# A change to a kernel

A Trainium2 kernel in Tile. Each change is traced through the code before it is run; then its result is given, and at the end why.

## The reference

~~~python
import numpy as np
import jax
import jax.numpy as jnp
def _softmax(x, axis=-1):
    return jax.nn.softmax(x, axis=axis)
def _gelu(x):
    return jax.nn.gelu(x, approximate=True)
def _silu(x):
    return jax.nn.silu(x)
def _sigmoid(x):
    return jax.nn.sigmoid(x)
def _layernorm(x, axis=-1, eps=1e-05):
    m = jnp.mean(x, axis=axis, keepdims=True)
    v = jnp.var(x, axis=axis, keepdims=True)
    return (x - m) / jnp.sqrt(v + eps)
def _scatter_add(tgt, idx, src, axis=0):
    return tgt.at[idx].add(src)
def _segment_sum(src, seg, n):
    return jax.ops.segment_sum(src, seg, n)
kernel_name = 'mk_xattn_seq_d1_seqx_r4_bc1146'
def setup_inputs(seed: int=0):
    np.random.seed(seed)
    _w = jnp.asarray
    def _rec_inputs():
        import jax
        import jax.numpy as jnp
        _rk = jax.random.key(seed)
        x = -0.0003929 + 0.9999 * jax.random.normal(jax.random.fold_in(_rk, 1), (32, 112, 512), jnp.float32)
        _lenS = 112 - jax.random.randint(jax.random.fold_in(_rk, 7), (32,), 0, max(1, 112 // 4) + 1, jnp.int32)
        _lenS2 = 375 - jax.random.randint(jax.random.fold_in(_rk, 8), (32,), 0, max(1, 375 // 4) + 1, jnp.int32)
        _ctx_2048P = jax.random.normal(jax.random.fold_in(_rk, 11), (32, 16, 512), jnp.float32)
        _ctx_2048c = jax.random.dirichlet(jax.random.fold_in(_rk, 511), 0.3 * jnp.ones((16,), jnp.float32), (32, 375))
        _ctx_2048t = jnp.einsum('bsk,bkd->bsd', _ctx_2048c, _ctx_2048P)
        _ctx_2048t = _ctx_2048t * jax.lax.rsqrt(jnp.mean(jnp.square(_ctx_2048t)) + 1e-12) * 0.953939
        ctx_2048 = -8.57375e-05 + 0.999917 * (_ctx_2048t + 0.3 * jax.random.normal(jax.random.fold_in(_rk, 611), (32, 375, 512), jnp.float32))
        _validS = jnp.arange(112)[None, :] < _lenS[:, None]
        _validS2 = jnp.arange(375)[None, :] < _lenS2[:, None]
        _causal = jnp.tril(jnp.ones((112, 112), dtype=bool))
        mask_BxS2_bf1 = jnp.ones((32, 375), dtype=bool)
        return (x, ctx_2048, mask_BxS2_bf1)
    x, ctx_2048, mask_BxS2_bf1 = _rec_inputs()
    def _L0_xattn_setup():
        import jax, jax.numpy as jnp
        import numpy as np
        HIDDEN = 512
        HEADS = 16
        HEAD_DIM = HIDDEN // HEADS
        LN_EPS = 1e-05
        GATE_INIT = 0.5
        def _layer_norm(x, gamma, beta):
            mu = jnp.mean(x, axis=-1, keepdims=True)
            var = jnp.mean(jnp.square(x - mu), axis=-1, keepdims=True)
            return (x - mu) * jax.lax.rsqrt(var + LN_EPS) * gamma + beta
        key = jax.random.key(seed)
        ks = jax.random.split(key, 8)
        B, T_TEXT, T_AUDIO = (4, 512, 375)
        s = 0.02
        return {'hidden_states': jax.random.normal(ks[0], (B, T_TEXT, HIDDEN), jnp.float32), 'audio_kv': jax.random.normal(ks[1], (B, T_AUDIO, HIDDEN), jnp.float32), 'audio_attention_mask': jnp.ones((B, T_AUDIO), dtype=bool), 'Wq': jax.random.normal(ks[2], (HIDDEN, HIDDEN), jnp.float32) * s, 'Wk': jax.random.normal(ks[3], (HIDDEN, HIDDEN), jnp.float32) * s, 'Wv': jax.random.normal(ks[4], (HIDDEN, HIDDEN), jnp.float32) * s, 'Wo': jax.random.normal(ks[5], (HIDDEN, HIDDEN), jnp.float32) * s, 'ln_gamma': jnp.ones((HIDDEN,), jnp.float32), 'ln_beta': jnp.zeros((HIDDEN,), jnp.float32), 'gate': jnp.array([GATE_INIT], jnp.float32)}
    _L0_xattn_all = _L0_xattn_setup()
    _L0_xattn_in = {k: v for k, v in _L0_xattn_all.items() if k in ('Wq', 'Wk', 'Wv', 'Wo', 'ln_gamma', 'ln_beta', 'gate')}
    del _L0_xattn_all
    return {'x': x, 'ctx_2048': ctx_2048, 'mask_BxS2_bf1': mask_BxS2_bf1, 'L0_xattn_Wq': _L0_xattn_in['Wq'], 'L0_xattn_Wk': _L0_xattn_in['Wk'], 'L0_xattn_Wv': _L0_xattn_in['Wv'], 'L0_xattn_Wo': _L0_xattn_in['Wo'], 'L0_xattn_ln_gamma': _L0_xattn_in['ln_gamma'], 'L0_xattn_ln_beta': _L0_xattn_in['ln_beta'], 'L0_xattn_gate': _L0_xattn_in['gate']}
def reference(x, ctx_2048, mask_BxS2_bf1, L0_xattn_Wq, L0_xattn_Wk, L0_xattn_Wv, L0_xattn_Wo, L0_xattn_ln_gamma, L0_xattn_ln_beta, L0_xattn_gate):
    import jax
    import jax.numpy as jnp
    def _L0_xattn_ref(hidden_states, audio_kv, audio_attention_mask, Wq, Wk, Wv, Wo, ln_gamma, ln_beta, gate):
        import jax, jax.numpy as jnp
        import numpy as np
        HIDDEN = 512
        HEADS = 16
        HEAD_DIM = HIDDEN // HEADS
        LN_EPS = 1e-05
        GATE_INIT = 0.5
        def _layer_norm(x, gamma, beta):
            mu = jnp.mean(x, axis=-1, keepdims=True)
            var = jnp.mean(jnp.square(x - mu), axis=-1, keepdims=True)
            return (x - mu) * jax.lax.rsqrt(var + LN_EPS) * gamma + beta
        B, Tt, D = hidden_states.shape
        Ta = audio_kv.shape[1]
        scale = HEAD_DIM ** (-0.5)
        a = _layer_norm(audio_kv, ln_gamma, ln_beta)
        Q = (hidden_states @ Wq.T).reshape(B, Tt, HEADS, HEAD_DIM).transpose(0, 2, 1, 3)
        K = (a @ Wk.T).reshape(B, Ta, HEADS, HEAD_DIM).transpose(0, 2, 1, 3)
        V = (a @ Wv.T).reshape(B, Ta, HEADS, HEAD_DIM).transpose(0, 2, 1, 3)
        scores = jnp.einsum('bhtd,bhsd->bhts', Q, K) * scale
        mask = audio_attention_mask[:, None, None, :]
        scores = jnp.where(mask, scores, jnp.float32(-jnp.inf))
        attn = jax.nn.softmax(scores, axis=-1)
        out = jnp.einsum('bhts,bhsd->bhtd', attn, V)
        out = out.transpose(0, 2, 1, 3).reshape(B, Tt, D)
        out = out @ Wo.T
        return hidden_states + jnp.tanh(gate) * out
    x = _L0_xattn_ref(x, ctx_2048, mask_BxS2_bf1, L0_xattn_Wq, L0_xattn_Wk, L0_xattn_Wv, L0_xattn_Wo, L0_xattn_ln_gamma, L0_xattn_ln_beta, L0_xattn_gate)
    return x
_drawn_inputs = setup_inputs
def setup_inputs(seed=0):
    import zlib
    import numpy as np
    out = dict(_drawn_inputs(seed))
    spreads = {'L0_xattn_ln_gamma': (1.0, 0.6), 'L0_xattn_ln_beta': (0.0, 0.8)}
    factors = {'L0_xattn_Wq': 8.0, 'L0_xattn_Wk': 8.0}
    for name, (base, spread) in spreads.items():
        noise = np.random.default_rng([zlib.crc32(name.encode()), seed]).standard_normal(out[name].shape)
        drawn = base * np.exp(spread * noise) if base else spread * noise
        out[name] = jnp.asarray(drawn.astype(out[name].dtype))
    for name, factor in factors.items():
        out[name] = (out[name] * factor).astype(out[name].dtype)
    return out
~~~

## The kernel

This version passes the check below.

~~~python
import heapq
import math
from contextlib import ExitStack
import concourse.bass as bass
import concourse.tile as tile
from concourse import mybir
from concourse.masks import make_identity
from concourse._compat import with_exitstack
F32 = mybir.dt.float32
F32R = mybir.dt.float32r
F16 = mybir.dt.float16
U32 = mybir.dt.uint32
AF = mybir.ActivationFunctionType
ALU = mybir.AluOpType
AX = mybir.AxisListType
PSUM = bass.MemoryType.PSUM
G = 4
H = 16
HD = 32
KT = 4
NC3 = 3
CP = 125
NAT = 9
CW = CP
NS = NC3 * CW
KP = NS + 3
VP = 2 * HD + 2
BIG = 32768.0
EXP_MASK = 0x7F800000
LOG_TOP = 12.0 * math.log(2.0)
EPS = 1e-5
SQRT_D = math.sqrt(512.0)
X_TOP = 4096.0
WQ_TOP = 32.0
WO_TOP = 4096.0
Q_DOWN = 1.0 / 8192.0
@with_exitstack
def xattn_kernel(
    ctx: ExitStack,
    tc: tile.TileContext,
    x: bass.AP,
    cx: bass.AP,
    mask: bass.AP,
    wq: bass.AP,
    wk: bass.AP,
    wv: bass.AP,
    wo: bass.AP,
    gamma: bass.AP,
    beta: bass.AP,
    gate: bass.AP,
    out: bass.AP,
):
    nc = tc.nc
    B, NQ, D = x.shape
    NG = B // G
    GQ = G * NQ
    AW = GQ + 16
    keep = ctx.enter_context(tc.tile_pool(name="keep", bufs=1))
    ps_pj = ctx.enter_context(tc.tile_pool(name="ps_pj", bufs=3, space=PSUM))
    ps_qk = ctx.enter_context(tc.tile_pool(name="ps_qk", bufs=2, space=PSUM))
    ps_mx = ctx.enter_context(tc.tile_pool(name="ps_mx", bufs=2, space=PSUM))
    ps_av = ctx.enter_context(tc.tile_pool(name="ps_av", bufs=1, space=PSUM))
    def kt(shape, dt, name):
        return keep.tile(shape, dt, name=name, tag=name)
    seq = [0]
    queue = []
    clock = [0.0]
    def put(pos, fn, *a):
        seq[0] += 1
        heapq.heappush(queue, (pos, seq[0], fn, a))
    def later(delay, fn, *a):
        put(clock[0] + delay, fn, *a)
    def drain():
        while queue:
            pos, _, fn, a = heapq.heappop(queue)
            clock[0] = pos
            fn(*a)
    def nm(s):
        seq[0] += 1
        return f"{s}_{seq[0]}"
    def bank():
        return ps_pj.tile([128, 512], F32, name=nm("pj"), tag="pj")
    ident = kt([128, 128], F32, "ident")
    wT = {}
    for w in "kvqo":
        wT[w] = (kt([128, KT, D], F16, f"w{w}h"), kt([128, KT, D], F16, f"w{w}l"))
    bk = kt([128, KT], F32, "bk")
    bv = kt([128, KT], F32, "bv")
    bvr = kt([128, D], F32, "bvr")
    qc = kt([128, 1], F32, "qc")
    x16 = tuple(kt([128, G * D], F16, f"x16{i}") for i in range(2))
    o16 = tuple(kt([128, D], F16, f"o16{i}") for i in range(2))
    tg = kt([128, 1], F32, "tg")
    mbias = kt([128, NC3, B], F32, "mbias")
    mrow = kt([B, KP], F16, "mrow")
    kst_all = kt([128, 2, H, KP], F16, "kst")
    qst_all = kt([128, 2, G, H, NQ], F16, "qst")
    vct_all = kt([128, 2, NC3, H, VP], F16, "vct")
    at_all = kt([128, 2, NAT, AW], F16, "at")
    kst = [kst_all[:, i] for i in range(2)]
    qst = [qst_all[:, i // G, i % G] for i in range(2 * G)]
    vct = [vct_all[:, i] for i in range(2)]
    ath = [at_all[:, 0, i] for i in range(NAT)]
    atl = [at_all[:, 1, i] for i in range(NAT)]
    xh = tuple(kt([128, NC3 * D], F16, f"xh{i}") for i in range(2))
    aT_all = kt([128, 2, 2, NC3, KT, 128], F16, "aT")
    aT = [[aT_all[:, b, i] for i in range(2)] for b in range(2)]
    khi = kt([128, KT, KP], F16, "khi")
    klo = kt([128, KT, KP], F16, "klo")
    x_pool = ctx.enter_context(tc.tile_pool(name="x_pool", bufs=1))
    cx_pool = ctx.enter_context(tc.tile_pool(name="cx_pool", bufs=2))
    def load_ctx(b):
        t = cx_pool.tile([128, NC3, D], F32, name=nm("cx"), tag="cx")
        src = cx[b].rearrange("(p c) f -> p c f", c=NC3)
        nc.sync.dma_start(out=t[0:112], in_=src[0:112])
        nc.sync.dma_start(out=t[112:CP], in_=src[112:CP])
        return t
    st = {}
    def load_next(b):
        st["cx", b] = load_ctx(b)
    w_pool = ctx.enter_context(tc.tile_pool(name="w_pool", bufs=2))
    xt_pool = ctx.enter_context(tc.tile_pool(name="xt_pool", bufs=1))
    q_pool = ctx.enter_context(tc.tile_pool(name="q_pool", bufs=2))
    mhalf = kt([128, NC3], F32, "mhalf")
    half = kt([128, KT], F32, "half")
    def ln(b, gap=1.2, lag=2.0, lo_eng=None, turn_at=16.8):
        lo_eng = lo_eng or nc.gpsimd
        t = st["cx", b]
        s6 = w_pool.tile([128, NC3, 6], F32, name=nm("s6"), tag="s6")
        mv = w_pool.tile([128, NC3, 2], F32, name=nm("mv"), tag="mv")
        rs = w_pool.tile([128, NC3], F32, name=nm("rs"), tag="rs")
        ve = w_pool.tile([128, NC3], F32, name=nm("ve"), tag="ve")
        def stats(c):
            ins = nc.vector.bn_stats(out=s6[:CP, c], in_=t[:CP, c])
            if b in (1, 2):
                tc.keep_in_program_order(ins)
            nc.vector.bn_aggr(out=mv[:CP, c], in_=s6[:CP, c])
        def rstd():
            nc.gpsimd.tensor_scalar(out=ve[:CP], in0=mv[:CP, :, 1], scalar1=EPS, scalar2=None, op0=ALU.add)
            nc.gpsimd.tensor_tensor(rs[:CP], ve[:CP], mhalf[:CP], op=ALU.pow)
        def norm(c):
            nc.vector.tensor_scalar(
                out=t[:CP, c],
                in0=t[:CP, c],
                scalar1=mv[:CP, c, 0:1],
                scalar2=rs[:CP, c : c + 1],
                op0=ALU.subtract,
                op1=ALU.mult,
            )
        def hi(c):
            nc.vector.tensor_copy(xh[0][:CP, D * c : D * c + D], t[:CP, c])
        def lo(c):
            lo_eng.tensor_tensor(
                xh[1][:CP, D * c : D * c + D], t[:CP, c], xh[0][:CP, D * c : D * c + D], op=ALU.subtract
            )
        def turn_over(i):
            nc.sync.dma_start(
                out=aT[b % 2][i].rearrange("p c k s -> p (c k) s"), in_=xh[i], transpose=True
            )
        for c in range(NC3):
            later(gap * c, stats, c)
            later(gap * (c + 3) + lag, norm, c)
            later(gap * (c + 3) + lag + 0.1, hi, c)
            later(gap * (c + 3) + lag + 0.2, lo, c)
        later(gap * 2 + 0.1, rstd)
        later(turn_at, turn_over, 0)
        later(turn_at + 1.6, turn_over, 1)
    def split3(p, lhs, rhs, data_left=True):
        pairs = ((0, 0), (0, 1), (1, 0)) if data_left else ((0, 0), (1, 0), (0, 1))
        fns = []
        for i, (a, b) in enumerate(pairs):
            for k in range(KT):
                first, last = i == 0 and k == 0, i == 2 and k == KT - 1
                fns.append((lhs(a, k), rhs(b, k), first, last))
        for l, r, f, s in fns:
            nc.tensor.matmul(p, l, r, start=f, stop=s)
    def k_proj(b, m):
        p = bank()
        a = aT[b % 2]
        split3(
            p[:, :NS].rearrange("p (c s) -> p c s", c=NC3),
            lambda i, k: wT["k"][i][:, k, 128 * m : 128 * m + 128],
            lambda i, k: a[i][:, :, k, 0:CP],
            data_left=False,
        )
        pv, hi, lo, bi = p[:, :NS], khi[:, m, 0:NS], klo[:, m, 0:NS], bk[:, m : m + 1]
        later(2.0, lambda: nc.scalar.activation(hi, pv, AF.Identity, bias=bi))
        later(
            2.8,
            lambda: nc.vector.scalar_tensor_tensor(
                out=lo, in0=pv, scalar=bi, in1=hi, op0=ALU.add, op1=ALU.subtract
            ),
        )
    def q_load(g):
        t = x_pool.tile([128, G, D], F32, name=nm("x"), tag="x")
        nc.sync.dma_start(out=t[:NQ], in_=x[G * g : G * g + G].rearrange("b q f -> q b f"))
        st["x", g] = t
    def over(t, off, n=KT):
        d = "a b c d e"[: 2 * len(t.shape) - 3]
        f = t.rearrange(f"p {d} -> p ({d})")
        return f[:, off : off + 2 * n * D].bitcast(F32).rearrange("p (m i) -> p m i", m=n)
    nat = {
        "k": over(qst_all, 0),
        "q": over(kst_all, H * KP),
        "v": over(vct_all, 2 * NC3 * H * VP - 2 * KT * D),
        "o": over(at_all, 0),
    }
    def load_perm(t, w):
        for j in range(4):
            nc.sync.dma_start(
                out=t[32 * j : 32 * j + 32],
                in_=w[128 * j : 128 * j + 128].rearrange("(m d) i -> d m i", d=HD),
            )
    def load_nat(t, w):
        nc.sync.dma_start(out=t, in_=w.rearrange("(m p) i -> p m i", p=128))
    def spread_max(dst, col):
        p = ps_av.tile([128, 512], F32, name=nm("sp"), tag="av")
        n = col.shape[0]
        nc.tensor.matmul(p[:, :n], col.broadcast_to([n, 128]), ident[:n, :n], start=True, stop=True)
        later(0.5, lambda: nc.vector.tensor_reduce(out=dst, in_=p[:, :n], axis=AX.X, op=ALU.max))
    def pow2(dst, src):
        nc.vector.tensor_scalar(
            out=dst.bitcast(U32), in0=src.bitcast(U32), scalar1=EXP_MASK, scalar2=None, op0=ALU.bitwise_and
        )
    def k_stack(b, j):
        t = kst[b % 2]
        if j == 0:
            nc.sync.dma_start(out=t[96:97], in_=mrow[b : b + 1].unsqueeze(1).broadcast_to([1, H, KP]))
        for r, s in ((0, khi), (64, khi), (32, klo)):
            nc.sync.dma_start(out=t[r : r + 32, 4 * j : 4 * j + 4], in_=s[32 * j : 32 * j + 32])
    def v_proj(b, c):
        p = bank()
        a = aT[b % 2]
        split3(
            p,
            lambda i, k: a[i][:, c, k],
            lambda i, k: wT["v"][i][:, k],
        )
        v = vct[b % 2]
        pv = p[:CP].rearrange("p (h d) -> p h d", h=H)
        hi, lo = v[:CP, c, :, 0:HD], v[:CP, c, :, HD + 1 : VP - 1]
        later(2.7, lambda: nc.scalar.copy(hi, pv))
        later(3.5, lambda: nc.vector.tensor_tensor(lo, pv, hi, op=ALU.subtract))
    def q_scale(g, lag=2.5, gap=0.9):
        t = st["x", g]
        ax = w_pool.tile([128, G + 1], F32, name=nm("ax"), tag="ax")
        d = w_pool.tile([128, 1], F32, name=nm("d"), tag="d")
        p2 = w_pool.tile([128, 1], F32, name=nm("p2"), tag="p2")
        sc = q_pool.tile([128, 1], F32, name=nm("sc"), tag="sc", bufs=3)
        st["sc", g] = sc
        xT = tuple(xt_pool.tile([128, G, KT, NQ], F16, name=nm("xT"), tag=f"xT{i}") for i in range(2))
        st["xT", g] = xT
        st["q", g] = tuple(q_pool.tile([128, G, KT, NQ], F16, name=nm("q"), tag=f"q{i}", bufs=1) for i in range(2))
        def top(i):
            nc.vector.tensor_reduce(
                out=ax[:NQ, i : i + 1], in_=t[:NQ, i], axis=AX.X, op=ALU.max, apply_absolute_value=True
            )
        def tops():
            nc.vector.tensor_reduce(out=ax[:NQ, G : G + 1], in_=ax[:NQ, 0:G], axis=AX.X, op=ALU.max)
            spread_max(d, ax[:NQ, G : G + 1])
        def fin():
            nc.vector.tensor_scalar(out=d, in0=d, scalar1=1e-30, scalar2=None, op0=ALU.max)
            pow2(p2, d)
            nc.vector.tensor_scalar(out=d, in0=p2, scalar1=1.0 / X_TOP, scalar2=None, op0=ALU.mult)
            nc.vector.reciprocal(d, d)
            nc.vector.tensor_scalar(out=sc, in0=p2, scalar1=qc, scalar2=None, op0=ALU.mult)
        def hi(i):
            nc.scalar.activation(x16[0][:NQ, D * i : D * i + D], t[:NQ, i], AF.Copy, scale=d[:NQ])
        def lo(i):
            nc.vector.scalar_tensor_tensor(
                out=x16[1][:NQ, D * i : D * i + D],
                in0=t[:NQ, i],
                scalar=d[:NQ],
                in1=x16[0][:NQ, D * i : D * i + D],
                op0=ALU.mult,
                op1=ALU.subtract,
            )
        def turn_over(i):
            nc.sync.dma_start(
                out=xT[i].rearrange("p b k q -> p (b k) q"), in_=x16[i][:NQ], transpose=True
            )
        for i in range(G):
            later(0.6 * i, top, i)
            later(lag + 1.6 + gap * i, hi, i)
            later(lag + 1.6 + gap * (i + 1), lo, i)
        later(lag, tops)
        later(lag + 0.9, fin)
        later(lag + 1.7 + 4 * gap, turn_over, 0)
        later(lag + 1.7 + 5 * gap, turn_over, 1)
    def q_proj(g, m):
        p = bank()
        xT = st["xT", g]
        pv = p[:, :GQ].rearrange("p (b q) -> p b q", b=G)
        split3(
            pv,
            lambda i, k: wT["q"][i][:, k, 128 * m : 128 * m + 128],
            lambda i, k: xT[i][:, :, k],
            data_left=False,
        )
        hi, lo = st["q", g]
        later(2.4, lambda: nc.scalar.activation(hi[:, :, m], pv, AF.Copy, scale=Q_DOWN))
        later(
            3.2,
            lambda: nc.vector.scalar_tensor_tensor(
                out=lo[:, :, m], in0=pv, scalar=Q_DOWN, in1=hi[:, :, m], op0=ALU.mult, op1=ALU.subtract
            ),
        )
    def q_stack(g, j, r):
        src = st["q", g][r == 64]
        t = qst_all[r : r + 32, g % 2, :, 4 * j : 4 * j + 4]
        nc.sync.dma_start(out=t, in_=src[32 * j : 32 * j + 32])
    def max_head(b, h):
        if h == 0:
            st["M", b] = w_pool.tile([128, H], F32, name=nm("M"), tag="M")
        p = ps_mx.tile([128, 512], F32, name=nm("mx"), tag="mx")
        nc.tensor.matmul(p[:NQ, :NS], qst[b % (2 * G)][:97, h], kst[b % 2][:97, h, 0:NS], start=True, stop=True)
        m = st["M", b][:NQ, h : h + 1]
        later(0.3, lambda: nc.vector.tensor_reduce(out=m, in_=p[:NQ, :NS], axis=AX.X, op=ALU.max))
    def max_rows(b):
        p = bank()
        nc.tensor.transpose(p[:H, :NQ], st["M", b][:NQ], ident[:NQ, :NQ])
        mm = w_pool.tile([H, 2, NQ], F16, name=nm("mm"), tag="mm")
        t = qst[b % (2 * G)]
        def rows():
            nc.vector.tensor_scalar(out=mm[:, 0], in0=p[:H, :NQ], scalar1=-1.0 / BIG, scalar2=None, op0=ALU.mult)
            nc.vector.scalar_tensor_tensor(
                out=mm[:, 1], in0=mm[:, 0], scalar=-BIG, in1=p[:H, :NQ], op0=ALU.mult, op1=ALU.subtract
            )
            for r in range(2):
                nc.sync.dma_start(out=t[97 + r : 98 + r], in_=mm[:, r])
        later(0.3, rows)
    def at_slot(b, g, c):
        return (3 * (4 * b + g) + c) % NAT
    def qk(b, g, c):
        p = ps_qk.tile([128, 512], F32, name=nm("qk"), tag="qk")
        k, q = kst[b % 2], qst[b % (2 * G)]
        for i in range(4):
            h = 4 * g + i
            nc.tensor.matmul(
                p[:, NQ * i : NQ * i + NQ], k[:99, h, CW * c : CW * c + 128], q[:99, h], start=True, stop=True
            )
        s = at_slot(b, g, c)
        e = e_pool.tile([128, D], F32, name=nm("e"), tag="e")
        sc = st["sc", b // G][:CP]
        bi = mbias[:CP, c, b : b + 1]
        hi, lo = ath[s][:CP, :GQ], atl[s][:CP, :GQ]
        later(0.3, lambda: nc.scalar.activation(e[:CP, :GQ], p[:CP, :GQ], AF.Exp, bias=bi, scale=sc))
        later(0.9, lambda: nc.scalar.copy(hi, e[:CP, :GQ]))
        later(1.7, lambda: nc.gpsimd.tensor_tensor(lo, e[:CP, :GQ], hi, op=ALU.subtract))
    def av(b, g):
        if g == 0:
            st["o", b] = o_pool.tile([128, H, HD], F32, name=nm("o"), tag="o")
        p = ps_av.tile([128, 512], F32, name=nm("av"), tag="av")
        p = p[:, : 4 * VP].rearrange("p (i v) -> p i v", i=4)
        v = vct[b % 2]
        for i in range(4):
            h = 4 * g + i
            for c in range(NC3):
                s = at_slot(b, g, c)
                nc.tensor.matmul(
                    p[:, i, 0 : VP - 1], ath[s][:CP, NQ * i : NQ * i + 128], v[:CP, c, h, 0 : VP - 1],
                    start=c == 0, stop=False, skip_group_check=True,
                )
            for c in range(NC3):
                s = at_slot(b, g, c)
                nc.tensor.matmul(
                    p[:, i, 0 : HD + 1], atl[s][:CP, NQ * i : NQ * i + 128], v[:CP, c, h, 0 : HD + 1],
                    start=False, stop=c == 2, skip_group_check=True,
                )
        t = w_pool.tile([128, 4, HD], F32, name=nm("t"), tag="t")
        u = w_pool.tile([128, 4, HD], F32, name=nm("u"), tag="u", bufs=1)
        r = w_pool.tile([128, 4, 1], F32, name=nm("r"), tag="r")
        o = st["o", b][:NQ, 4 * g : 4 * g + 4]
        def evac():
            nc.vector.reciprocal(r[:NQ], p[:NQ, :, HD : HD + 1])
            nc.vector.tensor_tensor(u[:NQ], p[:NQ, :, 0:HD], t[:NQ], op=ALU.add)
            nc.vector.tensor_tensor(o, u[:NQ], r[:NQ].broadcast_to([NQ, 4, HD]), op=ALU.mult)
        later(0.8, lambda: nc.scalar.copy(t[:NQ], p[:NQ, :, HD + 1 : VP - 1]))
        later(1.3, evac)
    def o_trans(b):
        xf = w_pool.tile([128, D], F32, name=nm("xf"), tag="xf")
        nc.sync.dma_start(out=xf[:NQ], in_=x[b])
        st["xf", b] = xf
        o = st["o", b].rearrange("p h d -> p (h d)")[:NQ]
        hi, lo = o16[0][:NQ], o16[1][:NQ]
        oT = tuple(o_pool.tile([128, KT, NQ], F16, name=nm("oT"), tag=f"oT{i}", bufs=2) for i in range(2))
        st["oT", b] = oT
        def turn_over(i):
            nc.sync.dma_start(out=oT[i], in_=(hi, lo)[i], transpose=True)
        nc.gpsimd.tensor_tensor(o, o, bvr[:NQ], op=ALU.add)
        later(0.6, lambda: nc.scalar.copy(hi, o))
        later(1.2, lambda: nc.vector.tensor_tensor(lo, o, hi, op=ALU.subtract))
        later(1.3, turn_over, 0)
        later(1.9, turn_over, 1)
    def o_proj(b):
        p = bank()
        oT = st["oT", b]
        split3(p[:NQ], lambda i, k: oT[i][:, k], lambda i, k: wT["o"][i][:, k])
        xf = st["xf", b]
        def fin():
            nc.vector.scalar_tensor_tensor(
                out=xf[:NQ], in0=p[:NQ], scalar=tg[:NQ], in1=xf[:NQ], op0=ALU.mult, op1=ALU.add
            )
            nc.sync.dma_start(out=out[b], in_=xf[:NQ])
        later(2.8, fin)
    e_pool = ctx.enter_context(tc.tile_pool(name="e_pool", bufs=3))
    with tc.tile_pool(name="prep", bufs=1) as prep:
        bb = over(at_all, 2 * KT * D, 1)[:, 0]
        g4 = prep.tile([2 * KT, 128], F32, name="g4")
        gT = prep.tile([128, 2 * KT], F32, name="gT")
        gmx = prep.tile([128, 1], F32, name="gmx")
        mk = prep.tile([B, CP * NC3], mybir.dt.uint8, name="mk")
        mf = prep.tile([B, NC3, CW], F32, name="mf")
        gt = prep.tile([128, 1], F32, name="gt")
        rbig = prep.tile([1, KP], F16, name="rbig")
        rone = prep.tile([1, KP], F16, name="rone")
        def small(name, n=KT):
            return prep.tile([128, n], F32, name=name)
        ss = {w: small(f"ss_{w}") for w in "kqv"}
        rn = {w: small(f"rn_{w}") for w in "kqv"}
        up = {w: small(f"up_{w}") for w in "kv"}
        dn = {w: small(f"dn_{w}") for w in "kv"}
        gm = small("gm", 1)
        bm = small("bm", 1)
        ones = small("ones", 1)
        sb = small("sb")
        dno = small("dno")
        dnq = small("dnq")
        rq = small("rq", 1)
        om = small("om", 2)
        bias = {"k": bk, "v": bv}
        def norm_a(w, m, sq):
            nc.scalar.activation(sq, nat[w][:, m], AF.Square, accum_out=ss[w][:, m : m + 1])
        def norm_v(w, m, sq):
            nc.vector.scalar_tensor_tensor(
                out=sq, in0=nat[w][:, m], scalar=1.0, in1=nat[w][:, m], op0=ALU.mult, op1=ALU.mult,
                accum_out=ss[w][:, m : m + 1],
            )
        def norms(w):
            nc.gpsimd.tensor_scalar(out=ss[w], in0=ss[w], scalar1=1e-30, scalar2=None, op0=ALU.max)
            nc.gpsimd.tensor_tensor(rn[w], ss[w], half, op=ALU.pow)
        def dot(w, m):
            t = e_pool.tile([128, D], F32, name=nm("dot"), tag="e")
            nc.gpsimd.tensor_tensor(t, nat[w][:, m], bb, op=ALU.mult)
            later(4.0, lambda: nc.scalar.activation(t, t, AF.Copy, accum_out=bias[w][:, m : m + 1]))
        def dot_v(w, m):
            nc.vector.scalar_tensor_tensor(
                out=sq[1], in0=nat[w][:, m], scalar=1.0, in1=bb, op0=ALU.mult, op1=ALU.mult,
                accum_out=bias[w][:, m : m + 1],
            )
        def factors(w):
            nc.vector.tensor_scalar(out=rn[w], in0=rn[w], scalar1=gmx, scalar2=1e-30, op0=ALU.mult, op1=ALU.max)
            pow2(dn[w], rn[w])
            nc.vector.tensor_scalar(out=dn[w], in0=dn[w], scalar1=1.0 / 1024.0, scalar2=None, op0=ALU.mult)
            nc.vector.reciprocal(up[w], dn[w])
        def scale_v(w, m, by):
            nc.vector.tensor_scalar(
                out=nat[w][:, m], in0=nat[w][:, m], scalar1=by[:, m : m + 1], scalar2=None, op0=ALU.mult
            )
        def scale_a(w, m, by):
            nc.scalar.activation(nat[w][:, m], nat[w][:, m], AF.Copy, scale=by[:, m : m + 1])
        def turn_raw(w, k, rows):
            hi, lo = wT[w][0][:, k], wT[w][1][:, k]
            p = bank()
            for m in range(KT):
                nc.tensor.transpose(p[:, 128 * m : 128 * m + 128], nat[w][:, m, 128 * k : 128 * k + 128], ident)
            s = rows[:, k : k + 1]
            t = e_pool.tile([128, D], F32, name=nm("raw"), tag="e")
            later(0.5, lambda: nc.scalar.activation(t, p, AF.Copy, scale=s))
            later(1.0, lambda: nc.scalar.activation(hi, p, AF.Copy, scale=s))
            later(1.6, lambda: nc.gpsimd.tensor_tensor(lo, t, hi, op=ALU.subtract))
        def turn(w, k, rows=None):
            hi, lo = wT[w][0][:, k], wT[w][1][:, k]
            p = bank()
            for m in range(KT):
                nc.tensor.transpose(p[:, 128 * m : 128 * m + 128], nat[w][:, m, 128 * k : 128 * k + 128], ident)
            if rows is None:
                later(0.5, lambda: nc.scalar.copy(hi, p))
                later(1.1, lambda: nc.vector.tensor_tensor(lo, p, hi, op=ALU.subtract))
            else:
                s = rows[:, k : k + 1]
                later(0.5, lambda: nc.scalar.activation(hi, p, AF.Copy, scale=s))
                later(
                    1.1,
                    lambda: nc.vector.scalar_tensor_tensor(
                        out=lo, in0=p, scalar=s, in1=hi, op0=ALU.mult, op1=ALU.subtract
                    ),
                )
        def gamma_cols():
            p = bank()
            nc.tensor.transpose(p[:, : 2 * KT], g4, ident[: 2 * KT, : 2 * KT])
            nc.vector.tensor_copy(gT, p[:, : 2 * KT])
            nc.vector.tensor_reduce(out=gm, in_=gT[:, :KT], axis=AX.X, op=ALU.max, apply_absolute_value=True)
            nc.vector.scalar_tensor_tensor(
                out=sb, in0=gT[:, KT:], scalar=1.0, in1=gT[:, KT:], op0=ALU.mult, op1=ALU.mult, accum_out=bm
            )
            q = bank()
            nc.tensor.matmul(q[:, :128], gm.broadcast_to([128, 128]), ident, start=True, stop=True)
            nc.tensor.matmul(q[:, 128:129], bm.broadcast_to([128, 128]), ones, start=True, stop=True)
            def total():
                nc.vector.tensor_reduce(out=gmx, in_=q[:, :128], axis=AX.X, op=ALU.max)
                nc.vector.tensor_scalar(out=bm, in0=q[:, 128:129], scalar1=1e-30, scalar2=None, op0=ALU.max)
                nc.gpsimd.tensor_tensor(bm, bm, half[:, 0:1], op=ALU.pow)
                nc.vector.scalar_tensor_tensor(
                    out=gmx, in0=gmx, scalar=SQRT_D, in1=bm, op0=ALU.mult, op1=ALU.add
                )
            later(0.5, total)
        def q_bound():
            nc.vector.tensor_tensor(rn["q"], rn["q"], dn["k"], op=ALU.mult)
            nc.vector.tensor_reduce(out=rq, in_=rn["q"], axis=AX.X, op=ALU.max)
            spread_max(rq, rq)
            def fin():
                pow2(rq, rq)
                nc.vector.tensor_scalar(
                    out=qc, in0=rq, scalar1=1.0 / (WQ_TOP * X_TOP * Q_DOWN * math.sqrt(HD)), scalar2=None, op0=ALU.mult
                )
                nc.vector.tensor_scalar(out=rq, in0=rq, scalar1=1.0 / WQ_TOP, scalar2=None, op0=ALU.mult)
                nc.vector.reciprocal(rq, rq)
                nc.vector.tensor_scalar(out=dnq, in0=dn["k"], scalar1=rq, scalar2=None, op0=ALU.mult)
            later(0.6, fin)
        def o_bound():
            nc.vector.tensor_reduce(
                out=om[:, 0:1], in_=nat["o"].rearrange("p m i -> p (m i)"), axis=AX.X, op=ALU.max,
                apply_absolute_value=True,
            )
            nc.vector.tensor_reduce(out=om[:, 1:2], in_=dn["v"], axis=AX.X, op=ALU.max)
            spread_max(om[:, 0:1], om[:, 0:1])
            def second():
                spread_max(om[:, 1:2], om[:, 1:2])
            def fin():
                nc.vector.tensor_scalar(
                    out=om[:, 0:1], in0=om[:, 0:1], scalar1=1e-30, scalar2=om[:, 1:2], op0=ALU.max, op1=ALU.mult
                )
                pow2(om[:, 1:2], om[:, 0:1])
                nc.vector.tensor_scalar(out=om[:, 0:1], in0=om[:, 1:2], scalar1=1.0 / WO_TOP, scalar2=None, op0=ALU.mult)
                nc.vector.tensor_tensor(tg, tg, om[:, 0:1], op=ALU.mult)
                nc.vector.reciprocal(om[:, 0:1], om[:, 0:1])
                nc.vector.tensor_scalar(out=dno, in0=dn["v"], scalar1=om[:, 0:1], scalar2=None, op0=ALU.mult)
            later(0.7, second)
            later(1.4, fin)
        def bias_rows():
            p = bank()
            for k in range(KT):
                nc.tensor.matmul(
                    p[:, 128 * k : 128 * k + 128], bv[:, k : k + 1].broadcast_to([128, 128]), ident, start=True, stop=True
                )
            nc.vector.tensor_copy(bvr, p)
        def masks():
            nc.vector.tensor_copy(mf, mk.rearrange("b (p c) -> b c p", c=NC3))
            nc.vector.memset(mrow, 0.0)
            nc.vector.tensor_scalar(
                out=mrow[:, 0:NS].rearrange("b (c p) -> b c p", c=NC3),
                in0=mf,
                scalar1=BIG,
                scalar2=-BIG,
                op0=ALU.mult,
                op1=ALU.add,
            )
            p = bank()
            for c in range(NC3):
                nc.tensor.transpose(p[:CW, c * B : c * B + B], mf[:, c], ident[:B, :B])
            nc.vector.tensor_scalar(
                out=mbias[:CW],
                in0=p[:CW, : NC3 * B].rearrange("p (c b) -> p c b", c=NC3),
                scalar1=1e30,
                scalar2=-1e30,
                op0=ALU.mult,
                op1=ALU.add,
            )
            nc.vector.tensor_scalar(out=mbias[:CW], in0=mbias[:CW], scalar1=LOG_TOP, scalar2=None, op0=ALU.add)
        def const_rows():
            for i in range(2):
                t = qst_all[96:97, i].rearrange("p b h q -> p (b h) q")
                nc.sync.dma_start(out=t, in_=rbig[:, 0:NQ].unsqueeze(1).broadcast_to([1, G * H, NQ]))
            for t in kst:
                nc.sync.dma_start(out=t[97:98], in_=rbig.unsqueeze(1).broadcast_to([1, H, KP]))
                nc.sync.dma_start(out=t[98:99], in_=rone.unsqueeze(1).broadcast_to([1, H, KP]))
        def pads():
            nc.gpsimd.memset(khi[:, :, NS:KP], 0.0)
            nc.gpsimd.memset(klo[:, :, NS:KP], 0.0)
            nc.gpsimd.memset(vct_all[:, :, :, :, HD : HD + 1], 1.0)
        with tc.manual_schedule():
            make_identity(nc, ident)
            nc.gpsimd.memset(half, 0.5)
            nc.gpsimd.memset(ones, 1.0)
            nc.gpsimd.memset(mhalf, -0.5)
            for i in range(2):
                nc.gpsimd.memset(xh[i][96:128], 0.0)
            nc.gpsimd.memset(rbig, BIG)
            nc.gpsimd.memset(rone, 1.0)
            nc.scalar.activation(tg, half[:, 0:1], AF.Exp)
            nc.sync.dma_start(out=g4[:KT], in_=gamma.rearrange("(k p) -> k p", p=128))
            nc.sync.dma_start(out=g4[KT:], in_=beta.rearrange("(k p) -> k p", p=128))
            load_next(0)
            load_perm(nat["k"], wk)
            nc.sync.dma_start(out=bb, in_=beta.partition_broadcast(128))
            load_perm(nat["q"], wq)
            q_load(0)
            nc.sync.dma_start(out=mk, in_=mask)
            nc.sync.dma_start(out=gt, in_=gate.partition_broadcast(128))
            load_nat(nat["v"], wv)
            if B > 1:
                load_next(1)
            load_nat(nat["o"], wo)
            sq = [ps_qk.tile([128, D], F32, name=nm("sq"), tag="qk") for _ in range(2)]
            def warm(n):
                p = ps_mx.tile([128, 512], F32, name=nm("warm"), tag="mx")
                for _ in range(n):
                    nc.tensor.matmul(p[:, :128], ident, ident, start=True, stop=True)
            put(3.5, gamma_cols)
            put(5.0, ln, 0, 0.7, 1.2, nc.vector, 5.4)
            put(5.1, warm, 12)
            for m in range(3):
                put(8.7 + 0.65 * m, norm_a, "k", m, sq[0])
            put(9.7, norm_v, "k", 3, sq[1])
            put(10.8, norms, "k")
            for m in range(3):
                put(10.3 + 0.6 * m, dot_v, "k", m)
            put(12.1, factors, "k")
            put(12.7, scale_v, "k", 0, up["k"])
            put(12.7, scale_a, "k", 1, up["k"])
            put(13.1, scale_v, "k", 2, up["k"])
            put(13.3, scale_a, "k", 3, up["k"])
            put(12.4, warm, 6)
            for k in range(KT):
                put(13.9 + 0.5 * k, turn, "k", k, gT)
            put(17.9, dot_v, "k", 3)
            put(18.5, lambda: nc.vector.tensor_tensor(bk, bk, up["k"], op=ALU.mult))
            for m in range(KT):
                put(16.9 + 1.95 * m, k_proj, 0, m)
                put(20.2 + 0.4 * m, scale_v, "q", m, dnq)
                put(15.0 + 0.65 * m, norm_a, "q", m, sq[0])
                put(17.5 + 1.2 * m, dot, "v", m)
            put(20.3, q_scale, 0, 3.0)
            put(18.0, norms, "q")
            put(19.0, q_bound)
            put(21.6, turn, "q", 0)
            put(22.65, turn, "q", 1)
            put(23.1, turn, "q", 2)
            put(24.65, turn, "q", 3)
            put(26.0, const_rows)
            for m in range(KT):
                put(30.5 + 2.3 * m, q_proj, 0, m)
                put(25.6 + 0.65 * m, norm_a, "v", m, sq[1])
                put(29.7 + 0.4 * m, scale_v, "v", m, up["v"])
            put(28.0, norms, "v")
            put(29.0, factors, "v")
            put(31.3, lambda: nc.vector.tensor_tensor(bv, bv, up["v"], op=ALU.mult))
            for k in range(KT):
                put((31.15, 31.2, 33.45, 33.5)[k], turn, "v", k, gT)
            put(34.0, pads)
            drain()
        masks()
        nc.scalar.activation(tg, gt, AF.Tanh)
        o_bound()
        drain()
        for k in range(KT):
            turn_raw("o", k, dno)
            drain()
        bias_rows()
        drain()
        nc.gpsimd.memset(at_all[:, :, :, GQ:AW], 0.0)
        drain()
    o_pool = ctx.enter_context(tc.tile_pool(name="o_pool", bufs=1))
    if NG > 1:
        q_load(1)
    if B > 2:
        load_next(2)
    ctx.enter_context(tc.manual_schedule(engines={mybir.EngineType.SP}))
    L = 30.4
    LN_AT, LOAD_AT, OT_AT, OP_AT = 17.0, 5.2, 22.0, 29.5
    for t in range(B):
        z = t * L
        if t:
            for m in range(KT):
                put(z + 2.57 * m, k_proj, t, m)
        f = z if t else -10.0
        for j in range(4):
            put(f + 12.0 + 2.0 * j, k_stack, t, j)
        if t % G == 0:
            for j in range(4):
                for i in range(3):
                    put(f + 1.0 + 0.5 * (3 * j + i), q_stack, t // G, j, 32 * i)
        for c in range(NC3):
            put(f + 10.3 + 4.1 * c, v_proj, t, c)
        for h in range(H):
            put(z + 17.0 + 1.55 * h, max_head, t, h)
        put(z + 42.2, max_rows, t)
        if t == 0 and B > 1:
            put(-9.0, ln, 1)
        if t + 2 < B:
            put(z + LN_AT, ln, t + 2)
        if t + 3 < B:
            put(z + LOAD_AT, load_next, t + 3)
        g, r = divmod(t, G)
        g += 1
        if g < NG:
            if r == 0:
                put(z + 0.3, q_scale, g)
            if r == 1 and g + 1 < NG:
                put(z + 23.1, q_load, g + 1)
            put(z + 26.3, q_proj, g, r)
        for hg in range(4):
            for c in range(NC3):
                put(z + 46.0 + 2.0 * (3 * hg + c), qk, t, hg, c)
            put(z + 46.0 + 6.0 * hg + 7.6, av, t, hg)
        put(z + 2 * L + OT_AT, o_trans, t)
        put(z + 2 * L + OP_AT, o_proj, t)
    drain()
_INS = (
    "x",
    "ctx_2048",
    "mask_BxS2_bf1",
    "L0_xattn_Wq",
    "L0_xattn_Wk",
    "L0_xattn_Wv",
    "L0_xattn_Wo",
    "L0_xattn_ln_gamma",
    "L0_xattn_ln_beta",
    "L0_xattn_gate",
)
def kernel(**inputs):
    import numpy as _np
    import concourse.bacc as _bacc
    from concourse.bass_utils import run_bass_kernel_spmd as _run
    nc = _bacc.Bacc("TRN2", target_bir_lowering=False, num_devices=1)
    arrays, args = {}, []
    for name in _INS:
        a = _np.ascontiguousarray(inputs[name])
        if a.dtype == _np.bool_:
            a = a.view(_np.uint8)
        arrays[f"in_{name}_dram"] = a
        args.append(nc.dram_tensor(f"in_{name}_dram", a.shape, mybir.dt.from_np(a.dtype), kind="ExternalInput").ap())
    shape = tuple(inputs["x"].shape)
    args.append(nc.dram_tensor("out_0_dram", shape, F32, kind="ExternalOutput").ap())
    with tile.TileContext(nc, schedule_with_timeline_sim=True) as tc:
        xattn_kernel(tc, *args)
    r = _run(nc, [arrays], core_ids=[0])
    return r.results[0]["out_0_dram"]
~~~

## The check

Each version is built for the chip and then run in the instruction-level simulator with its race detector on. The run must end, and the outputs must be finite and agree with the reference within bounds. A version can fail by a data race, a semaphore race, a deadlock, NaN or inf, wrong values, a read of memory that it has not written, or a refusal by the build. The simulator fills memory that was never written with NaN and refuses most reads of bytes that still belong to an earlier tile. Tile gives a tile its slot at its first write; tiles of one tag take their slots in the order in which the code first writes them, while other ready work may be reordered; a deadlock over slots is found when the kernel is built. The race detector takes semaphore waits and drains, with what follows from them, as order. Queue order serves between TensorE's matmuls and transposes, except in the row-tile case below; on another engine it does not order a compute instruction's write after an earlier compute instruction's read, whatever the distance. It also counts as data races, when nothing orders them, two engines on one PSUM bank and 32-partition quadrant, reads included; two matmuls from different row tiles of one tiling mode into one bank and quadrant; and two Pool instructions in which different Q7 cores both read or both write the same 16 partitions, the cores being counted from each operand's start partition. A wait on an engine's compute instruction covers its earlier compute instructions. Most reads of SBUF or PSUM bytes last written under another tensor's name are refused, padding included.

## Change 1, to the kernel above

~~~diff
--- before.py
+++ after.py
@@ -123,8 +123,11 @@
     q_pool = ctx.enter_context(tc.tile_pool(name="q_pool", bufs=2))
     mhalf = kt([128, NC3], F32, "mhalf")
     half = kt([128, KT], F32, "half")
-    def ln(b, gap=1.2, lag=2.0, lo_eng=None, turn_at=16.8):
+    LN_FAST = (0.7, 3.3, 3.3, 3.4, 0.7, 5.4, 7.0)
+    LN_SLOW = (3.0, 11.0, 11.7, 12.4, 4.0, 26.0, 27.7)
+    def ln(b, at=LN_SLOW, lo_eng=None):
         lo_eng = lo_eng or nc.gpsimd
+        gap, norm_at, hi_at, lo_at, step, t0_at, t1_at = at
         t = st["cx", b]
         s6 = w_pool.tile([128, NC3, 6], F32, name=nm("s6"), tag="s6")
         mv = w_pool.tile([128, NC3, 2], F32, name=nm("mv"), tag="mv")
@@ -159,12 +162,12 @@
             )
         for c in range(NC3):
             later(gap * c, stats, c)
-            later(gap * (c + 3) + lag, norm, c)
-            later(gap * (c + 3) + lag + 0.1, hi, c)
-            later(gap * (c + 3) + lag + 0.2, lo, c)
+            later(norm_at + step * c, norm, c)
+            later(hi_at + step * c, hi, c)
+            later(lo_at + step * c, lo, c)
         later(gap * 2 + 0.1, rstd)
-        later(turn_at, turn_over, 0)
-        later(turn_at + 1.6, turn_over, 1)
+        later(t0_at, turn_over, 0)
+        later(t1_at, turn_over, 1)
     def split3(p, lhs, rhs, data_left=True):
         pairs = ((0, 0), (0, 1), (1, 0)) if data_left else ((0, 0), (1, 0), (0, 1))
         fns = []
@@ -241,7 +244,14 @@
         hi, lo = v[:CP, c, :, 0:HD], v[:CP, c, :, HD + 1 : VP - 1]
         later(2.7, lambda: nc.scalar.copy(hi, pv))
         later(3.5, lambda: nc.vector.tensor_tensor(lo, pv, hi, op=ALU.subtract))
-    def q_scale(g, lag=2.5, gap=0.9):
+    Q_FAST = ((0.0, 0.6, 1.2, 1.8), 3.0, 3.9, (4.6, 5.5, 6.4, 7.3), 0.9, 8.3, 9.2)
+    Q_SECOND = ((0.0, 1.0, 2.0, 3.0), 5.0, 6.0, (8.0, 10.0, 12.0, 14.0), 1.5, 17.0, 18.7)
+    def q_slow(L):
+        return (
+            (0.0, 6.0, 12.0, 18.0), 22.0, 23.0, (L, L + 12.0, 2 * L, 2 * L + 12.0), 3.0, 3 * L + 1.0, 3 * L + 2.7
+        )
+    def q_scale(g, at):
+        top_at, tops_at, fin_at, hi_at, lo_lag, t0_at, t1_at = at
         t = st["x", g]
         ax = w_pool.tile([128, G + 1], F32, name=nm("ax"), tag="ax")
         d = w_pool.tile([128, 1], F32, name=nm("d"), tag="d")
@@ -280,13 +290,13 @@
                 out=xT[i].rearrange("p b k q -> p (b k) q"), in_=x16[i][:NQ], transpose=True
             )
         for i in range(G):
-            later(0.6 * i, top, i)
-            later(lag + 1.6 + gap * i, hi, i)
-            later(lag + 1.6 + gap * (i + 1), lo, i)
-        later(lag, tops)
-        later(lag + 0.9, fin)
-        later(lag + 1.7 + 4 * gap, turn_over, 0)
-        later(lag + 1.7 + 5 * gap, turn_over, 1)
+            later(top_at[i], top, i)
+            later(hi_at[i], hi, i)
+            later(hi_at[i] + lo_lag, lo, i)
+        later(tops_at, tops)
+        later(fin_at, fin)
+        later(t0_at, turn_over, 0)
+        later(t1_at, turn_over, 1)
     def q_proj(g, m):
         p = bank()
         xT = st["xT", g]
@@ -608,7 +618,7 @@
                 for _ in range(n):
                     nc.tensor.matmul(p[:, :128], ident, ident, start=True, stop=True)
             put(3.5, gamma_cols)
-            put(5.0, ln, 0, 0.7, 1.2, nc.vector, 5.4)
+            put(5.0, ln, 0, LN_FAST, nc.vector)
             put(5.1, warm, 12)
             for m in range(3):
                 put(8.7 + 0.65 * m, norm_a, "k", m, sq[0])
@@ -631,7 +641,7 @@
                 put(20.2 + 0.4 * m, scale_v, "q", m, dnq)
                 put(15.0 + 0.65 * m, norm_a, "q", m, sq[0])
                 put(17.5 + 1.2 * m, dot, "v", m)
-            put(20.3, q_scale, 0, 3.0)
+            put(20.3, q_scale, 0, Q_FAST)
             put(18.0, norms, "q")
             put(19.0, q_bound)
             put(21.6, turn, "q", 0)
@@ -668,44 +678,49 @@
         load_next(2)
     ctx.enter_context(tc.manual_schedule(engines={mybir.EngineType.SP}))
     L = 30.4
-    LN_AT, LOAD_AT, OT_AT, OP_AT = 17.0, 5.2, 22.0, 29.5
+    MX_AT, MX_GAP, MR_LAG, QK_LAG, QK_GAP = 15.0, 1.75, 1.0, 3.5, 2.3
+    AV_LAG, OT_LAG, OP_LAG, LN_AT, LOAD_AT = 8.0, 2.0, 10.0, 4.0, 2.0
     for t in range(B):
         z = t * L
+        f = z if t else -10.0
+        g, r = divmod(t, G)
         if t:
             for m in range(KT):
                 put(z + 2.57 * m, k_proj, t, m)
-        f = z if t else -10.0
         for j in range(4):
             put(f + 12.0 + 2.0 * j, k_stack, t, j)
-        if t % G == 0:
+        if r == 0:
             for j in range(4):
                 for i in range(3):
-                    put(f + 1.0 + 0.5 * (3 * j + i), q_stack, t // G, j, 32 * i)
+                    put(f + 4.0 + 0.6 * (3 * j + i), q_stack, g, j, 32 * i)
         for c in range(NC3):
             put(f + 10.3 + 4.1 * c, v_proj, t, c)
         for h in range(H):
-            put(z + 17.0 + 1.55 * h, max_head, t, h)
-        put(z + 42.2, max_rows, t)
+            put(z + MX_AT + MX_GAP * h, max_head, t, h)
+        put(z + MX_AT + 16 * MX_GAP + MR_LAG, max_rows, t)
         if t == 0 and B > 1:
             put(-9.0, ln, 1)
         if t + 2 < B:
             put(z + LN_AT, ln, t + 2)
         if t + 3 < B:
             put(z + LOAD_AT, load_next, t + 3)
-        g, r = divmod(t, G)
-        g += 1
-        if g < NG:
-            if r == 0:
-                put(z + 0.3, q_scale, g)
-            if r == 1 and g + 1 < NG:
-                put(z + 23.1, q_load, g + 1)
-            put(z + 26.3, q_proj, g, r)
+        if t == 0 and NG > 1:
+            put(0.3, q_scale, 1, Q_SECOND)
+        if r == 0 and t and g + 2 < NG:
+            put(z + 2.0, q_load, g + 2)
+        if t == 0 and NG > 2:
+            put(20.0, q_load, 2)
+        if r == 1 and g + 2 < NG:
+            put(z + 3.0, q_scale, g + 2, q_slow(L))
+        if g + 1 < NG:
+            put(z + 26.3, q_proj, g + 1, r)
+        q0 = z + MX_AT + 16 * MX_GAP + QK_LAG
         for hg in range(4):
             for c in range(NC3):
-                put(z + 46.0 + 2.0 * (3 * hg + c), qk, t, hg, c)
-            put(z + 46.0 + 6.0 * hg + 7.6, av, t, hg)
-        put(z + 2 * L + OT_AT, o_trans, t)
-        put(z + 2 * L + OP_AT, o_proj, t)
+                put(q0 + QK_GAP * (3 * hg + c), qk, t, hg, c)
+            put(q0 + 3 * QK_GAP * hg + AV_LAG, av, t, hg)
+        put(q0 + 9 * QK_GAP + AV_LAG + OT_LAG, o_trans, t)
+        put(q0 + 9 * QK_GAP + AV_LAG + OP_LAG, o_proj, t)
     drain()
 _INS = (
     "x",
~~~

### Trace

1. Hunks in order.
- `ln`: takes an offset tuple `at` in place of `gap`/`lag`/`turn_at`. It touches `cx` tiles (2 slots), `s6/mv/rs/ve` (2 slots), single-buffered `xh[0..1]` and `aT[b % 2]`.
- The `later` calls of `ln`: new positions for norm, hi, lo and both transposes.
- `Q_FAST`, `Q_SECOND`, `q_slow` and `q_scale(g, at)`: tile `x` (1 slot), `x16`, `xT` (1 slot), `sc` (3 slots), `d`.
- Two prologue calls: `ln, 0, LN_FAST, nc.vector` and `q_scale, 0, Q_FAST`.
- Main loop: new constants for max, qk, av, o_trans, o_proj, ln, load; `q_load`/`q_scale` moved further ahead. It touches `kst`, `vct`, `qst`, `at_all`, and PSUM tags `mx`, `qk`, `av`, `pj`. Shapes, operands and allocations are unchanged.

2. Rule of order. `drain` pops by position and calls each function, so positions fix program order. Tile derives dependencies from that order. A write emitted too early to a `keep` buffer gets proper semaphores, yet later reads see the new bytes. Sizes: B=32, G=4, NG=8, L=30.4.

3. Prologue tuples. `LN_FAST`: old norm at 0.7*3+1.2=3.3, hi 3.4, lo 3.5. The new values are norm 3.3, hi 3.3, lo 3.4, step 0.7. Does hi at the same position precede norm? `put` breaks ties by `seq`, and `later(norm_at ...)` is called first for each c, so norm(c) still precedes hi(c). Lo 3.4 follows. Transposes at 5.4 and 7.0 follow lo(2) at 4.8. `Q_FAST`: hi 4.6..7.3, lo +0.9 up to 8.2, transposes 8.3 and 9.2, as before. Closed.

4. `ln` in the steady state. `put(z + LN_AT, ln, t + 2)` with LN_AT=4 gives stats at z+4, 7, 10; rstd z+10.1; norm z+15, 19, 23; hi z+15.7, 19.7, 23.7; lo z+16.4, 20.4, 24.4; transposes z+30.0 and z+31.7. `aT[t%2]` was last read by `v_proj(t, 2)` at z+18.5, and its next reader is `k_proj(t+2)` at z+60.8. For `xh`, the preceding call `ln(t+1)` transposes at z-0.4 and z+1.3, before hi at z+15.7. Good for t>=1.

5. First trip: does `ln(1)` keep the same distance from `ln(2)`? It is put at -9.0, not at z-26.4.
- `ln(1)`: hi(0) at 2.7, lo(2) at 11.4, `turn_over` 0 at -9+26.0=17.0, `turn_over` 1 at -9+27.7=18.7.
- `ln(2)`, put at 4.0: hi(0) at 15.7 through `nc.vector.tensor_copy(xh[0][:CP, D * c : D * c + D], t[:CP, c])`, lo(0) at 16.4.

So both writes of batch 2 into columns 0..511 of `xh` come before the transposes of batch 1, which read all of `xh[i]`. hi(1) at 19.7 and lo(1) at 20.4 are after them. `aT[1]` for batch 1 therefore receives chunk 0 of batch 2: 125 of 375 keys and values belong to the wrong context. `xh` is one untagged-rotation buffer from `keep`, so no slot rule intervenes. The old positions had batch 1's transposes at 7.8 and 9.4, `ln(2)` starting at 17. This fault stands: finite, wrong data for batch 1.

6. `cx` slots at the start. `load_next(3)` at 2.0 wants the slot of `cx(1)`, which `ln(1)` reads until 11.4. SP alone is under `manual_schedule` there, so SP waits at this DMA. Does `ln(1)` need a later SP instruction? Its norms, hi and lo on VectorE and GpSimd need `cx(1)` (loaded in the prologue) and the `xh` reads of `ln(0)`, also in the prologue. The in-order `stats` of b=2 need `cx(2)`, loaded before. No cycle: a delay only. In later trips `cx(t+1)` ends at z-6.0, before z+2.

7. Query path. `q_scale(1)` at 0.3: last lo 0.3+15.5=15.8, transposes 17.3 and 19.0; `q_load(2)` at 20 reuses `x` afterwards. `q_proj(1,0)` at 26.3 reads `xT(1)`. `q_scale(2)` at 33.4: hi from 63.8 up to 33.4+72.8=106.2, last lo 109.2, transposes at 125.6 and 127.3. `q_proj(1,3)` at 117.5 is before `xT(2)` is first written, and `q_proj(2,0)` at 147.9 follows. `q_load(3)` at 123.6 follows lo at 109.2. `sc(3)` is written at 155+23=178; `sc(0)` is last read at about 163.3. Keys exist in time: `st["x", 2]` at 20 before 33.4. `q_stack(1)` at 125.6 to 132.2 follows `q_proj(1,3)` +3.2=120.7, and `q(2)` is first written at 150.3. Closed.

8. `kst`. q0 = z+15+28+3.5 = z+46.5. Last `qk(t)` at z+46.5+25.3=z+71.8. `k_stack(t+2, 0)` is at z+60.8+12=z+72.8. It follows by 1.0, so it closes. `max_head(t,h)` at z+15+1.75h: h=0 follows `k_stack` j=0 at z+12, h=12 at z+36 follows j=3 at z+18. `max_rows` at z+44, its DMAs at z+44.3, before qk at z+46.5.

9. `vct`: does the same two-batch distance hold for V? `put(q0 + 3 * QK_GAP * hg + AV_LAG, av, t, hg)` puts hg=3 at z+46.5+20.7+8.0=z+75.2. `v_proj(t+2, 0)` is at z+60.8+10.3=z+71.1, with `nc.scalar.copy(hi, pv)` at z+73.8 and the lo subtraction at z+74.6, into `vct[(t+2)%2]`, the same buffer. `av(t,3)` then reads `v[:CP, 0, h]` for h=12..15 after batch t+2 overwrote them. Chunk 1 is written at z+77.9, too late to matter; hg=2 at z+68.3 is safe. Old value for hg=3: z+71.6, before z+73.8. So in every batch 0..29, heads 12 to 15 multiply the attention of batch t with a third of V from batch t+2. Batch 0, for example: `av(0,3)` at 75.2 against writes at 73.8 and 74.6.

10. Remaining buffers. `at` slots: slot reuse is three groups apart, written at 20.7+0.9 against `av` at 8.0, after q0+6.9hg; lo of c=2 at 6.3 precedes 8.0. Tile `o`: evac of hg=3 at q0+30.0, `o_trans` at q0+30.7; the next batch's first evac is at q0+39.7. `xf` and `oT` (2 slots each) end near q0+41.5, well before reuse at q0+91.5. No slot cycle appears.

11. Size of the error. With `Wq` and `Wk` multiplied by 8 the scores are spread widely, so softmax favours few keys; wrong V rows for a third of them change the attention term of order 0.1, far above the rounding that the f16 hi/lo splits are built to remove. Everything stays finite: `vct` chunk 0 holds valid numbers and its ones columns are untouched.

12. Weighing. Steps 5 and 9 are certain on every schedule, because program order itself is wrong and Tile synchronises faithfully to it; this makes neither a race nor an unwritten read. The startup SP wait of step 6 is a candidate for a deadlock and closes on the printed dependencies. The forecast is wrong values: batch 1 through `xh`, and heads 12 to 15 of nearly all batches through `vct`.

Verdict before the run: it gives wrong values (chance of passing: 3 in 100).

### Result

The version gave wrong values.

~~~text
output 0 (32, 112, 512): relative error 4.865e-02 (under 2e-2 is asked for); farthest at (1, 30, 304): 1.130925178527832 for 1.7855980396270752
~~~

## Trying a fix

Steps 5 and 9 found both faults. The farthest element, (1, 30, 304), lies in batch 1, which step 5's `xh` overwrite corrupts; step 9's `vct` overwrite adds to the relative error of 4.865e-02. Repair needs steady spacing for `ln(1)` and `v_proj` copies emitted after `av(t, 3)`.

~~~diff
--- before.py
+++ after.py
@@ -695,10 +695,10 @@
                     put(f + 4.0 + 0.6 * (3 * j + i), q_stack, g, j, 32 * i)
         for c in range(NC3):
-            put(f + 10.3 + 4.1 * c, v_proj, t, c)
+            put(f + 12.3 + 4.1 * c, v_proj, t, c)
         for h in range(H):
             put(z + MX_AT + MX_GAP * h, max_head, t, h)
         put(z + MX_AT + 16 * MX_GAP + MR_LAG, max_rows, t)
         if t == 0 and B > 1:
-            put(-9.0, ln, 1)
+            put(LN_AT - L, ln, 1)
         if t + 2 < B:
             put(z + LN_AT, ln, t + 2)
~~~

`ln(1)` now starts at -26.4, so its transposes stand at -0.4 and 1.3, before `ln(2)` writes `xh` at 15.7. The V copy of batch t+2 stands at z+75.8, after `av(t, 3)` at z+75.2. The last `v_proj` reads `aT` at z+20.5, before its rewrite at z+30.0. Allocations are unchanged; the remaining risk is a new order of waits over the `pj` banks or on SP, which shows no cycle. Chance of passing: 92 in 100.

The patched version passed the check.

The run confirms both moves together; neither was tested alone, and the patched version was not run on a chip. It cures the fault: each overwriting group is now emitted after the reads it destroyed. The change keeps its spread offsets; `v_proj` moves 2.0 later and `ln(1)` 17.4 earlier. The steady spacing of `ln(1)` is enough for `xh`, but the repair did not need all of it: by the printed offsets any start before -11.3 puts both of its transposes ahead of the writes of `ln(2)` at 15.7 and 16.4. The V margin is 0.6 (z+75.2 against z+75.8). An `AV_LAG` between 6.3 and 6.6 would mend `vct` too, with less room above `lo`.

## Why change 1 failed

The deciding rule is from the code: `drain` emits by position, and the waits keep that program order, even where a write stands ahead of a read of the old bytes. Before the change, batch 1's transposes at 7.8 and 9.4 preceded `ln(2)` at 17, and `av` at z+71.6 preceded z+73.8. A chip that runs the instructions with these waits would read the same overwritten bytes (inferred; not run).

The trace in hindsight. Steps 5 and 9 decided it, and their positions recount exactly, as do those in steps 3, 4, 6, 7, 8 and 10. Step 11 rested on a guess, "of order 0.1": no printed line gives that size, and the difference at the worst point alone is 0.655. The result settles step 6: the early `load_next(3)` at 2.0 caused no deadlock. It does not separate the shares of the two faults. The patched version has neither.

To carry over. When positions in a software-pipelined emission queue are moved, recompute for every buffer that the code itself reuses, single like `xh` or rotated by index like `vct`, the last read of the old batch against the first write of the new one. Do it separately for the first trip, whose start may not follow the loop's spacing.
